# A change to a kernel

A Trainium2 kernel in Tile for eight cores. Each change is traced through the code before it is run; then its result is given, and at the end why.

## The inputs

From the reference program:

~~~python
kernel_name = 'mk_flamingo_gated_d1_seqx_r8_f49a71'
~~~

The reference program's inputs, by name, type and shape, before any split over the cores:

~~~text
x: bfloat16 [32, 64, 128]
ctx_1024: bfloat16 [32, 64, 128]
g_xattn: bfloat16 [1]
g_ffn: bfloat16 [1]
L0_xattn_wq: bfloat16 [128, 128]
L0_xattn_bq: bfloat16 [128]
L0_xattn_wk: bfloat16 [128, 128]
L0_xattn_bk: bfloat16 [128]
L0_xattn_wv: bfloat16 [128, 128]
L0_xattn_bv: bfloat16 [128]
L0_xattn_wo: bfloat16 [128, 128]
L0_xattn_bo: bfloat16 [128]
L0_ffn_Wr: bfloat16 [128, 8]
L0_ffn_br: bfloat16 [8]
L0_ffn_Wg: bfloat16 [8, 128, 512]
L0_ffn_Wu: bfloat16 [8, 128, 512]
L0_ffn_Wd: bfloat16 [8, 512, 128]
~~~

## The kernel

This version passes the check below.

~~~python
from concourse import mybir
BF = mybir.dt.bfloat16
F32 = mybir.dt.float32
ALU = mybir.AluOpType
ACT = mybir.ActivationFunctionType
AX = mybir.AxisListType
ET = mybir.EngineType
E_ = 8
D = 128
H = 512
SCALE = 8 ** -0.5
NEG = -3.0e38
def input_shard_spec():
    mesh = ("core_a", "core_b", "hbm")
    return {"x": (mesh, None, None), "ctx_1024": (mesh, None, None)}
def kernel(tc, ins, outs):
    nc = tc.nc
    out = outs[0]
    V, S, G, T, SP = nc.vector, nc.scalar, nc.gpsimd, nc.tensor, nc.sync
    with tc.sbuf_pool(name="c", bufs=1) as cp, tc.sbuf_pool(name="h", bufs=3) as hp_, tc.psum_pool(
        name="big", bufs=4
    ) as pb, tc.psum_pool(name="pm", bufs=4) as pm, tc.manual_schedule(
        engines={ET.PE, ET.Activation, ET.DVE, ET.Pool}
    ):
        x_sb = cp.tile([128, 2, D], BF, name="x_sb")
        c_sb = cp.tile([128, 2, D], BF, name="c_sb")
        wq = cp.tile([128, D], BF, name="wq")
        wk = cp.tile([128, D], BF, name="wk")
        wv = cp.tile([128, D], BF, name="wv")
        wo = cp.tile([128, D], BF, name="wo")
        bqk = cp.tile([128, 2], BF, name="bqk")
        rows = cp.tile([1, 2, D], BF, name="rows")
        bc = cp.tile([128, 10], BF, name="bc")
        wr_sb = cp.tile([128, E_], BF, name="wr_sb")
        wg = cp.tile([128, E_, H], BF, name="wg")
        wu = cp.tile([128, E_, H], BF, name="wu")
        wd = cp.tile([128, E_, 4, D], BF, name="wd")
        S.preload_act_table_set("exp_and_others")
        SP.dma_start(out=x_sb[:], in_=ins["x"].rearrange("(t s) q d -> (s q) t d", t=2))
        SP.dma_start(out=c_sb[:], in_=ins["ctx_1024"].rearrange("(t s) q d -> (s q) t d", t=2))
        SP.dma_start(out=wk[:], in_=ins["L0_xattn_wk"][:, :])
        SP.dma_start(out=bqk[:, 1:2], in_=ins["L0_xattn_bk"][:].unsqueeze(1))
        SP.dma_start(out=wq[:], in_=ins["L0_xattn_wq"][:, :])
        SP.dma_start(out=wv[:], in_=ins["L0_xattn_wv"][:, :])
        SP.dma_start(out=wo[:], in_=ins["L0_xattn_wo"][:, :])
        SP.dma_start(out=wr_sb[:], in_=ins["L0_ffn_Wr"][:, :])
        SP.dma_start(out=rows[0:1, 1, :], in_=ins["L0_xattn_bo"][:].unsqueeze(0))
        SP.dma_start(out=bc[:, 8:9], in_=ins["g_xattn"][:].unsqueeze(0).to_broadcast([128, 1]))
        SP.dma_start(out=bc[:, 9:10], in_=ins["g_ffn"][:].unsqueeze(0).to_broadcast([128, 1]))
        SP.dma_start(out=bc[:, 0:8], in_=ins["L0_ffn_br"][:].unsqueeze(0).to_broadcast([128, 8]))
        def load_w(which, e):
            s = slice(e, e + 2)
            if which == "d":
                SP.dma_start(out=wd[:, s, :, :], in_=ins["L0_ffn_Wd"][s].rearrange("e (p c) d -> p e c d", c=4))
            else:
                dst, src = (wg, "L0_ffn_Wg") if which == "g" else (wu, "L0_ffn_Wu")
                SP.dma_start(out=dst[:, s, :], in_=ins[src][s].rearrange("e d h -> d e h"))
        for w, e in (("g", 0), ("g", 2), ("u", 0), ("g", 4), ("g", 6), ("u", 2), ("d", 0), ("u", 4), ("d", 2), ("u", 6), ("d", 4), ("d", 6)):
            load_w(w, e)
        ident = cp.tile([128, 128], BF, name="ident")
        identf = cp.tile([128, 128], F32, name="identf")
        maskn = cp.tile([128, 64], BF, name="maskn")
        maskt = cp.tile([128, 64], BF, name="maskt")
        id64x = cp.tile([128, 64, 8], BF, name="id64x")
        kmask = cp.tile([128, 8], F32, name="kmask")
        kmx = cp.tile([128, 8, 64], BF, name="kmx")
        blk = cp.tile([128, 128], BF, name="blk")
        ones = cp.tile([1, 128], BF, name="ones")
        om = cp.tile([128, 128], BF, name="om")
        mhalf = cp.tile([128, 1], F32, name="mhalf")
        vx = cp.tile([128, 2, 16, 9], BF, name="vx")
        V.memset(ident[:], 1.0)
        V.memset(maskn[:], 0.0)
        V.memset(maskt[:], 0.0)
        V.memset(mhalf[:], -0.5)
        V.memset(blk[:], 0.0)
        V.memset(blk[0:64, 0:64], 1.0)
        V.memset(blk[64:128, 64:128], 1.0)
        V.memset(ones[:], 1.0)
        G.affine_select(out=ident[:], in_=ident[:], pattern=[[-1, 128]], compare_op=ALU.is_equal, fill=0.0, base=0, channel_multiplier=1)
        for m, sg_ in ((maskn, 1), (maskt, -1)):
            for h in range(2):
                sl = slice(64 * h, 64 * h + 64)
                G.affine_select(out=m[sl, :], in_=m[sl, :], pattern=[[-sg_, 64]], compare_op=ALU.is_ge, fill=NEG, base=0, channel_multiplier=sg_)
        G.dma_start(out=bqk[:, 0:1], in_=ins["L0_xattn_bq"][:].unsqueeze(1))
        G.dma_start(out=rows[0:1, 0, :], in_=ins["L0_xattn_bv"][:].unsqueeze(0))
        V.tensor_tensor(
            out=id64x[:], in0=ident[:, 0:64].unsqueeze(2).to_broadcast([128, 64, 8]),
            in1=ident[:, 64:128].unsqueeze(2).to_broadcast([128, 64, 8]), op=ALU.add,
        )
        V.tensor_reduce(out=kmask[:], in_=ident[:].rearrange("p (r h j) -> p h r j", r=2, j=8), axis=AX.XY, op=ALU.max)
        V.tensor_copy(out=kmx[:], in_=kmask[:].unsqueeze(2).to_broadcast([128, 8, 64]))
        smat = {}
        stm = {}
        def score_bank(t, b):
            z = pb.tile([128, 8, 64], F32, name=f"s{t}{b}", tag="big")
            T.matmul(out=z[:], lhsT=ident[:], rhs=maskn[:].unsqueeze(1).to_broadcast([128, 8, 64]), start=True, stop=False, skip_group_check=True)
            smat[t, b] = z
        def score_t_bank(t, b):
            z = pb.tile([128, 64, 8], F32, name=f"st{t}{b}", tag="big")
            T.matmul(out=z[:], lhsT=ident[:], rhs=maskt[:].unsqueeze(2).to_broadcast([128, 64, 8]), start=True, stop=False, skip_group_check=True)
            stm[t, b] = z
        xn = cp.tile([128, 2, D], BF, name="xn")
        st = cp.tile([128, 2, 6], F32, name="st")
        mv = cp.tile([128, 2, 2], F32, name="mv")
        rs = cp.tile([128, 2, 1], F32, name="rs")
        wT = cp.tile([128, 4, 128], BF, name="wT")
        cT = cp.tile([128, 2, 128], BF, name="cT")
        xnT = cp.tile([128, 2, 128], BF, name="xnT")
        kb = cp.tile([128, 4, 64], BF, name="kb")
        kbig = cp.tile([128, 4, 8, 64], BF, name="kbig")
        qT = cp.tile([128, 2, 128], BF, name="qT")
        bqkf = cp.tile([128, 2], F32, name="bqkf")
        def ln_stats(t, src, st_, mv_, rs_):
            V.bn_stats(out=st_[:, t, :], in_=src)
            V.bn_aggr(out=mv_[:, t, :], in_=st_[:, t, :])
            V.tensor_scalar(out=rs_[:, t, :], in0=mv_[:, t, 1:2], scalar1=1e-5, scalar2=None, op0=ALU.add)
            G.tensor_tensor(out=rs_[:, t, :], in0=rs_[:, t, :], in1=mhalf[:], op=ALU.pow)
        def w_t(i, w):
            pw = pm.tile([128, 128], BF, name="pw", tag="m")
            T.transpose(out=pw[:], in_=w[:], identity=ident[:])
            S.copy(out=wT[:, i, :], in_=pw[:])
        def norm1(t):
            V.tensor_scalar(out=xn[:, t, :], in0=x_sb[:, t, :], scalar1=mv[:, t, 0:1], scalar2=rs[:, t, :], op0=ALU.subtract, op1=ALU.mult)
            pxn = pm.tile([128, 128], BF, name="pxn", tag="m")
            T.transpose(out=pxn[:], in_=xn[:, t, :], identity=ident[:])
            V.tensor_copy(out=xnT[:, t, :], in_=pxn[:])
        def q_proj(t):
            pq = pm.tile([128, 128], F32, name="pq", tag="m")
            T.matmul(out=pq[:], lhsT=wT[:, 1, :], rhs=xnT[:, t, :], start=True, stop=True)
            S.activation(out=qT[:, t, :], in_=pq[:], func=ACT.Identity, bias=bqkf[:, 0:1], scale=SCALE)
        def k_bias(t):
            S.activation(out=kb[:, 2 * t : 2 * t + 2], in_=pk[:, 2 * t : 2 * t + 2], func=ACT.Identity, bias=bqkf[:, 1:2])
        def k_mask(t, eng):
            ss = slice(2 * t, 2 * t + 2)
            eng.tensor_tensor(out=kbig[:, ss], in0=kb[:, ss].unsqueeze(2).to_broadcast([128, 2, 8, 64]), in1=kmx[:].unsqueeze(1).to_broadcast([128, 2, 8, 64]), op=ALU.mult)
        def scores(t):
            for s2 in range(2):
                for b in range(2):
                    r = slice(64 * b, 64 * b + 64)
                    T.matmul(
                        out=smat[t, b][64 * s2 : 64 * s2 + 64], lhsT=qT[r, t, 64 * s2 : 64 * s2 + 64],
                        rhs=kbig[r, 2 * t + s2, :, :], start=False, stop=True, skip_group_check=True,
                    )
        def scores_t(t):
            for hs in range(8):
                for s2 in range(2):
                    for b in range(2):
                        r = slice(64 * b, 64 * b + 64)
                        T.matmul(
                            out=stm[t, b][64 * s2 : 64 * s2 + 64, :, hs], lhsT=kbig[r, 2 * t + s2, hs, :],
                            rhs=qT[r, t, 64 * s2 : 64 * s2 + 64], start=False, stop=False, skip_group_check=True,
                        )
        score_bank(0, 0)
        score_bank(0, 1)
        score_t_bank(0, 0)
        score_t_bank(0, 1)
        ln_stats(0, x_sb[:, 0, :], st, mv, rs)
        pc = pm.tile([128, 2, 128], BF, name="pc", tag="m")
        for t in range(2):
            T.transpose(out=pc[:, t, :], in_=c_sb[:, t, :], identity=ident[:])
        V.tensor_copy(out=cT[:], in_=pc[:])
        w_t(0, wk)
        V.tensor_copy(out=bqkf[:, 1:2], in_=bqk[:, 1:2])
        pk = pm.tile([128, 4, 64], F32, name="pk", tag="m")
        T.matmul(out=pk[:], lhsT=wT[:, 0, :], rhs=cT[:].rearrange("p a (b c) -> p (a b) c", c=64), start=True, stop=True)
        k_bias(0)
        w_t(1, wq)
        norm1(0)
        V.tensor_scalar(out=bqkf[:, 0:1], in0=bqk[:, 0:1], scalar1=SCALE, scalar2=None, op0=ALU.mult)
        k_mask(0, V)
        q_proj(0)
        k_bias(1)
        scores(0)
        ln_stats(1, x_sb[:, 1, :], st, mv, rs)
        k_mask(1, G)
        nmx = cp.tile([128, 2, 2, 8], BF, name="nmx")
        pT = {}
        def softmax(t, b):
            V.tensor_reduce(out=nmx[:, t, b, :], in_=smat[t, b][:], axis=AX.X, op=ALU.max, negate=True)
            dg = hp_.tile([128, 64, 8], BF, name="dg")
            V.tensor_tensor(out=dg[:], in0=id64x[:], in1=nmx[:, t, b, :].unsqueeze(1).to_broadcast([128, 64, 8]), op=ALU.mult)
            T.matmul(out=stm[t, b][:], lhsT=blk[:], rhs=dg[:], start=False, stop=True, skip_group_check=True)
            p = cp.tile([128, 8, 64], BF, name=f"p{t}{b}")
            S.activation(out=p[:], in_=stm[t, b][:].rearrange("p a c -> p c a"), func=ACT.Exp)
            pT[t, b] = p
        def attend(t):
            po = pm.tile([128, 16, 9], F32, name="po", tag="m")
            for b in range(2):
                for hs in range(8):
                    for s2 in range(2):
                        r = slice(64 * s2, 64 * s2 + 64)
                        T.matmul(out=po[r, 8 * b + hs, :], lhsT=pT[t, b][r, hs, :], rhs=vx[r, t, 8 * b + hs, :], start=True, stop=True)
            return po
        x1 = cp.tile([128, 2, D], F32, name="x1")
        wrc = cp.tile([128, E_], F32, name="wrc")
        ri = cp.tile([128, 2, 16, 1], F32, name="ri")
        on = cp.tile([128, 2, 128], BF, name="on")
        oT = cp.tile([128, 2, 128], BF, name="oT")
        st2 = cp.tile([128, 2, 6], F32, name="st2")
        mv2 = cp.tile([128, 2, 2], F32, name="mv2")
        rs2 = cp.tile([128, 2, 1], F32, name="rs2")
        xn2 = cp.tile([128, 2, D], BF, name="xn2")
        xn2T = cp.tile([128, 2, 128], BF, name="xn2T")
        x1T = cp.tile([128, 2, 128], F32, name="x1T")
        xsT = cp.tile([128, 2, E_, 128], BF, name="xsT")
        gbs = cp.tile([128, E_, 128], BF, name="gbs")
        lg = cp.tile([128, 2, E_], F32, name="lg")
        m8 = cp.tile([128, 2, 8], F32, name="m8")
        ex = cp.tile([128, 2, E_], F32, name="ex")
        sm = cp.tile([128, 2, 1], F32, name="sm")
        gt = cp.tile([128, 2, E_], BF, name="gt")
        def o_norm(t, po):
            V.reciprocal(out=ri[:, t], in_=po[:, :, 8:9])
            V.tensor_tensor(out=on[:, t, :].rearrange("p (h c) -> p h c", c=8), in0=po[:, :, 0:8], in1=ri[:, t].to_broadcast([128, 16, 8]), op=ALU.mult)
        def o_trans(t):
            pot = pm.tile([128, 128], BF, name="pot", tag="m")
            T.transpose(out=pot[:], in_=on[:, t, :], identity=ident[:])
            S.copy(out=oT[:, t, :], in_=pot[:])
        def o_proj(t):
            pa = pm.tile([128, 128], F32, name="pa", tag="m")
            T.matmul(out=pa[:], lhsT=ones[0:1, :], rhs=rows[0:1, 1, :], start=True, stop=False)
            T.matmul(out=pa[:], lhsT=oT[:, t, :], rhs=wT[:, 3, :], start=False, stop=True)
            V.scalar_tensor_tensor(out=x1[:, t, :], in0=pa[:], scalar=tg[:, 0:1], in1=x_sb[:, t, :], op0=ALU.mult, op1=ALU.add)
        def x1_trans(t):
            px1 = pm.tile([128, 128], F32, name="px1", tag="m")
            T.transpose(out=px1[:], in_=x1[:, t, :], identity=identf[:])
            S.copy(out=x1T[:, t, :], in_=px1[:])
        def norm2(t):
            V.tensor_scalar(out=xn2[:, t, :], in0=x1[:, t, :], scalar1=mv2[:, t, 0:1], scalar2=rs2[:, t, :], op0=ALU.subtract, op1=ALU.mult)
            pn2 = pm.tile([128, 128], BF, name="pn2", tag="m")
            T.transpose(out=pn2[:], in_=xn2[:, t, :], identity=ident[:])
            V.tensor_copy(out=xn2T[:, t, :], in_=pn2[:])
        prs = {}
        def logits(t):
            prs[t] = pr = pm.tile([128, E_], F32, name="pr", tag="m")
            T.matmul(out=pr[:], lhsT=x1T[:, t, :], rhs=wrc[:], start=True, stop=True)
        def route(t):
            pr = prs[t]
            V.scalar_tensor_tensor(out=lg[:, t, :], in0=pr[:], scalar=rs2[:, t, :], in1=bc[:, 0:8], op0=ALU.mult, op1=ALU.add)
            V.max(out=m8[:, t, :], in_=lg[:, t, :])
            V.tensor_scalar(out=sm[:, t, :], in0=m8[:, t, 0:1], scalar1=m8[:, t, 1:2], scalar2=-0.5, op0=ALU.add, op1=ALU.mult)
        def route2(t):
            S.activation(out=ex[:, t, :], in_=lg[:, t, :], func=ACT.Tanh, bias=sm[:, t, :])
            V.tensor_scalar(out=ex[:, t, :], in0=ex[:, t, :], scalar1=1.0, scalar2=tg[:, 2:3], op0=ALU.add, op1=ALU.mult)
            V.scalar_tensor_tensor(out=gt[:, t, :], in0=lg[:, t, :], scalar=m8[:, t, 1:2], in1=ex[:, t, :], op0=ALU.is_ge, op1=ALU.mult)
        def gates(t, eh):
            es = slice(4 * eh, 4 * eh + 4)
            pg = pm.tile([128, 4, 128], F32, name="pg", tag="m")
            for e in range(4):
                T.matmul(out=pg[:, e, :], lhsT=gt[:, t, 4 * eh + e : 4 * eh + e + 1].to_broadcast([128, 128]), rhs=ident[:], start=True, stop=True)
            xb = xn2T[:, t, :].unsqueeze(1).to_broadcast([128, 4, 128])
            if t == 0:
                V.tensor_tensor(out=xsT[:, t, es, :], in0=pg[:], in1=xb, op=ALU.mult)
            else:
                S.copy(out=gbs[:, es, :], in_=pg[:])
                G.tensor_tensor(out=xsT[:, t, es, :], in0=gbs[:, es, :], in1=xb, op=ALU.mult)
        sgs = {}
        hhs = {}
        pys = {}
        every = [cp.tile([128, 8, D], BF, name=f"every{t}") for t in range(2)]
        mine = [cp.tile([128, D], BF, name=f"mine{t}") for t in range(2)]
        def gate_proj(t, e):
            wge = wg[:, e, :].rearrange("p (m c) -> p c m", c=4)
            g = pb.tile([128, 4, 128], F32, name="g", tag="big")
            for c in range(4):
                T.matmul(out=g[:, c, :], lhsT=wge[:, c, :], rhs=xn2T[:, t, :], start=True, stop=True)
            sg = hp_.tile([128, 4, 128], BF, name="sg", bufs=8)
            S.activation(out=sg[:], in_=g[:], func=ACT.Silu)
            sgs[t, e] = sg
        def up_proj(t, e):
            wue = wu[:, e, :].rearrange("p (m c) -> p c m", c=4)
            u = pb.tile([128, 4, 128], F32, name="u", tag="big")
            for c in range(4):
                T.matmul(out=u[:, c, :], lhsT=wue[:, c, :], rhs=xsT[:, t, e, :], start=True, stop=True)
            hh = hp_.tile([128, 4, 128], BF, name="hh")
            V.tensor_tensor(out=hh[:], in0=sgs[t, e][:], in1=u[:], op=ALU.mult)
            hhs[t, e] = hh
        def down_proj(t, e):
            if e == 0:
                pys[t] = pm.tile([128, D], F32, name="py", tag="m")
            for c in range(4):
                T.matmul(out=pys[t][:], lhsT=hhs[t, e][:, c, :], rhs=wd[:, e, c, :], start=e == 0 and c == 0, stop=e == E_ - 1 and c == 3)
        w_t(2, wv)
        w_t(3, wo)
        scores_t(0)
        V.memset(om[:], 1.0 / 128)
        softmax(0, 0)
        V.memset(vx[:, :, :, 8], 1.0)
        V.tensor_copy(out=identf[:], in_=ident[:])
        norm1(1)
        softmax(0, 1)
        pv = pm.tile([128, 2, 128], F32, name="pv", tag="m")
        T.matmul(out=pv[:], lhsT=ones[0:1, :], rhs=rows[0:1, 0:1, :].to_broadcast([1, 2, 128]), start=True, stop=False, skip_group_check=True)
        for t in range(2):
            T.matmul(out=pv[:, t, :], lhsT=cT[:, t, :], rhs=wT[:, 2, :], start=False, stop=t == 1, skip_group_check=True)
        S.copy(out=vx[:, :, :, 0:8], in_=pv[:].rearrange("p t (a c) -> p t a c", c=8))
        q_proj(1)
        score_bank(1, 0)
        score_bank(1, 1)
        scores(1)
        pwr = pm.tile([128, E_], F32, name="pwr", tag="m")
        T.matmul(out=pwr[:], lhsT=om[:], rhs=wr_sb[:], start=True, stop=True)
        V.tensor_sub(out=wrc[:], in0=wr_sb[:], in1=pwr[:])
        po0 = attend(0)
        score_t_bank(1, 0)
        score_t_bank(1, 1)
        scores_t(1)
        tg = cp.tile([128, 3], F32, name="tg")
        S.activation(out=tg[:, 0:2], in_=bc[:, 8:10], func=ACT.Tanh)
        softmax(1, 0)
        o_norm(0, po0)
        o_trans(0)
        softmax(1, 1)
        o_proj(0)
        V.tensor_scalar(out=tg[:, 2:3], in0=tg[:, 1:2], scalar1=0.5, scalar2=None, op0=ALU.mult)
        x1_trans(0)
        S.preload_act_table_set("silu_and_others")
        ln_stats(0, x1[:, 0, :], st2, mv2, rs2)
        logits(0)
        po1 = attend(1)
        norm2(0)
        gate_proj(0, 0)
        route(0)
        o_norm(1, po1)
        o_trans(1)
        route2(0)
        gate_proj(0, 1)
        o_proj(1)
        gates(0, 0)
        x1_trans(1)
        ln_stats(1, x1[:, 1, :], st2, mv2, rs2)
        gate_proj(0, 2)
        up_proj(0, 0)
        gate_proj(0, 3)
        logits(1)
        up_proj(0, 1)
        norm2(1)
        gates(0, 1)
        gate_proj(0, 4)
        route(1)
        route2(1)
        up_proj(0, 2)
        down_proj(0, 0)
        gates(1, 0)
        gates(1, 1)
        units = [(t, e) for t in range(2) for e in range(E_)]
        with tc.collective(replica_groups=[list(range(8))], shared_outs=[e[:] for e in every], sems=2) as cc:
            for n in range(1, 16):
                if n + 4 < 16:
                    gate_proj(*units[n + 4])
                if n + 2 < 16:
                    up_proj(*units[n + 2])
                down_proj(*units[n])
                t, e = units[n]
                if e == E_ - 1:
                    V.tensor_tensor(out=mine[t][:], in0=pys[t][:], in1=x1[:, t, :], op=ALU.add)
                    cc.remote_dma_broadcast_einops(every[t][:], mine[t][:], remote_sem=cc.sems[t], repeat="R p f -> S p R f")
            for t in range(2):
                cc.wait_inc(cc.sems[t], 16, acquire=[every[t][:]])
        ov = out.rearrange("(r t s) q d -> t (s q) r d", r=8, t=2)
        for t in range(2):
            SP.dma_start(out=ov[t], in_=every[t][:])
~~~

## The check

Each version is built for the chip and then run in the instruction-level simulator with its race detector on. The run must end, and the outputs must be finite and agree with the reference within bounds. A version can fail by a data race, a semaphore race, a deadlock, NaN or inf, wrong values, a read of memory that it has not written, or a refusal by the build. The simulator fills memory that was never written with NaN and refuses most reads of bytes that still belong to an earlier tile. Tile gives a tile its slot at its first write; tiles of one tag take their slots in the order in which the code first writes them, while other ready work may be reordered; a deadlock over slots is found when the kernel is built.

## Change 1, to the kernel above

~~~diff
--- before.py
+++ after.py
@@ -114,84 +114,97 @@
         def ln_stats(t, src, st_, mv_, rs_):
             V.bn_stats(out=st_[:, t, :], in_=src)
             V.bn_aggr(out=mv_[:, t, :], in_=st_[:, t, :])
-            V.tensor_scalar(out=rs_[:, t, :], in0=mv_[:, t, 1:2], scalar1=1e-5, scalar2=None, op0=ALU.add)
-            G.tensor_tensor(out=rs_[:, t, :], in0=rs_[:, t, :], in1=mhalf[:], op=ALU.pow)
+            G.scalar_tensor_tensor(out=rs_[:, t, :], in0=mv_[:, t, 1:2], scalar=1e-5, in1=mhalf[:], op0=ALU.add, op1=ALU.pow)
         def w_t(i, w):
             pw = pm.tile([128, 128], BF, name="pw", tag="m")
             T.transpose(out=pw[:], in_=w[:], identity=ident[:])
             S.copy(out=wT[:, i, :], in_=pw[:])
         def norm1(t):
             V.tensor_scalar(out=xn[:, t, :], in0=x_sb[:, t, :], scalar1=mv[:, t, 0:1], scalar2=rs[:, t, :], op0=ALU.subtract, op1=ALU.mult)
+        def xn_trans(t):
             pxn = pm.tile([128, 128], BF, name="pxn", tag="m")
             T.transpose(out=pxn[:], in_=xn[:, t, :], identity=ident[:])
-            V.tensor_copy(out=xnT[:, t, :], in_=pxn[:])
+            if t == 0:
+                V.tensor_copy(out=xnT[:, t, :], in_=pxn[:])
+            else:
+                S.copy(out=xnT[:, t, :], in_=pxn[:])
+        def warm(n):
+            pz = pm.tile([128, 512], F32, name="pz", tag="m")
+            T.matmul(out=pz[:, 0:n], lhsT=ident[:], rhs=kmx[:].rearrange("p a b -> p (a b)")[:, 0:n], start=True, stop=True)
         def q_proj(t):
             pq = pm.tile([128, 128], F32, name="pq", tag="m")
             T.matmul(out=pq[:], lhsT=wT[:, 1, :], rhs=xnT[:, t, :], start=True, stop=True)
             S.activation(out=qT[:, t, :], in_=pq[:], func=ACT.Identity, bias=bqkf[:, 0:1], scale=SCALE)
         def k_bias(t):
             S.activation(out=kb[:, 2 * t : 2 * t + 2], in_=pk[:, 2 * t : 2 * t + 2], func=ACT.Identity, bias=bqkf[:, 1:2])
-        def k_mask(t, eng):
-            ss = slice(2 * t, 2 * t + 2)
-            eng.tensor_tensor(out=kbig[:, ss], in0=kb[:, ss].unsqueeze(2).to_broadcast([128, 2, 8, 64]), in1=kmx[:].unsqueeze(1).to_broadcast([128, 2, 8, 64]), op=ALU.mult)
-        def scores(t):
+        def k_mask(eng, ss):
+            n = ss.stop - ss.start
+            eng.tensor_tensor(out=kbig[:, ss], in0=kb[:, ss].unsqueeze(2).to_broadcast([128, n, 8, 64]), in1=kmx[:].unsqueeze(1).to_broadcast([128, n, 8, 64]), op=ALU.mult)
+        def scores(t, b):
+            r = slice(64 * b, 64 * b + 64)
             for s2 in range(2):
-                for b in range(2):
-                    r = slice(64 * b, 64 * b + 64)
-                    T.matmul(
-                        out=smat[t, b][64 * s2 : 64 * s2 + 64], lhsT=qT[r, t, 64 * s2 : 64 * s2 + 64],
-                        rhs=kbig[r, 2 * t + s2, :, :], start=False, stop=True, skip_group_check=True,
-                    )
-        def scores_t(t):
+                T.matmul(
+                    out=smat[t, b][64 * s2 : 64 * s2 + 64], lhsT=qT[r, t, 64 * s2 : 64 * s2 + 64],
+                    rhs=kbig[r, 2 * t + s2, :, :], start=False, stop=True, skip_group_check=True,
+                )
+        def scores_t(t, b):
+            r = slice(64 * b, 64 * b + 64)
             for hs in range(8):
                 for s2 in range(2):
-                    for b in range(2):
-                        r = slice(64 * b, 64 * b + 64)
-                        T.matmul(
-                            out=stm[t, b][64 * s2 : 64 * s2 + 64, :, hs], lhsT=kbig[r, 2 * t + s2, hs, :],
-                            rhs=qT[r, t, 64 * s2 : 64 * s2 + 64], start=False, stop=False, skip_group_check=True,
-                        )
+                    T.matmul(
+                        out=stm[t, b][64 * s2 : 64 * s2 + 64, :, hs], lhsT=kbig[r, 2 * t + s2, hs, :],
+                        rhs=qT[r, t, 64 * s2 : 64 * s2 + 64], start=False, stop=False, skip_group_check=True,
+                    )
         score_bank(0, 0)
         score_bank(0, 1)
         score_t_bank(0, 0)
         score_t_bank(0, 1)
         ln_stats(0, x_sb[:, 0, :], st, mv, rs)
+        ln_stats(1, x_sb[:, 1, :], st, mv, rs)
         pc = pm.tile([128, 2, 128], BF, name="pc", tag="m")
         for t in range(2):
             T.transpose(out=pc[:, t, :], in_=c_sb[:, t, :], identity=ident[:])
         V.tensor_copy(out=cT[:], in_=pc[:])
         w_t(0, wk)
+        warm(512)
         V.tensor_copy(out=bqkf[:, 1:2], in_=bqk[:, 1:2])
         pk = pm.tile([128, 4, 64], F32, name="pk", tag="m")
         T.matmul(out=pk[:], lhsT=wT[:, 0, :], rhs=cT[:].rearrange("p a (b c) -> p (a b) c", c=64), start=True, stop=True)
         k_bias(0)
         w_t(1, wq)
         norm1(0)
-        V.tensor_scalar(out=bqkf[:, 0:1], in0=bqk[:, 0:1], scalar1=SCALE, scalar2=None, op0=ALU.mult)
-        k_mask(0, V)
+        warm(128)
+        xn_trans(0)
+        G.tensor_scalar(out=bqkf[:, 0:1], in0=bqk[:, 0:1], scalar1=SCALE, scalar2=None, op0=ALU.mult)
+        k_mask(V, slice(0, 2))
         q_proj(0)
         k_bias(1)
-        scores(0)
-        ln_stats(1, x_sb[:, 1, :], st, mv, rs)
-        k_mask(1, G)
+        k_mask(G, slice(3, 4))
+        norm1(1)
+        scores(0, 0)
+        scores(0, 1)
+        xn_trans(1)
+        k_mask(V, slice(2, 3))
         nmx = cp.tile([128, 2, 2, 8], BF, name="nmx")
         pT = {}
-        def softmax(t, b):
+        dgs = {}
+        def row_max(t, b):
             V.tensor_reduce(out=nmx[:, t, b, :], in_=smat[t, b][:], axis=AX.X, op=ALU.max, negate=True)
-            dg = hp_.tile([128, 64, 8], BF, name="dg")
+            dgs[t, b] = dg = hp_.tile([128, 64, 8], BF, name="dg")
             V.tensor_tensor(out=dg[:], in0=id64x[:], in1=nmx[:, t, b, :].unsqueeze(1).to_broadcast([128, 64, 8]), op=ALU.mult)
-            T.matmul(out=stm[t, b][:], lhsT=blk[:], rhs=dg[:], start=False, stop=True, skip_group_check=True)
+        def sub_exp(t, b):
+            T.matmul(out=stm[t, b][:], lhsT=blk[:], rhs=dgs[t, b][:], start=False, stop=True, skip_group_check=True)
             p = cp.tile([128, 8, 64], BF, name=f"p{t}{b}")
             S.activation(out=p[:], in_=stm[t, b][:].rearrange("p a c -> p c a"), func=ACT.Exp)
             pT[t, b] = p
-        def attend(t):
-            po = pm.tile([128, 16, 9], F32, name="po", tag="m")
-            for b in range(2):
-                for hs in range(8):
-                    for s2 in range(2):
-                        r = slice(64 * s2, 64 * s2 + 64)
-                        T.matmul(out=po[r, 8 * b + hs, :], lhsT=pT[t, b][r, hs, :], rhs=vx[r, t, 8 * b + hs, :], start=True, stop=True)
-            return po
+        pos = {}
+        def attend(t, b):
+            if b == 0:
+                pos[t] = pm.tile([128, 16, 9], F32, name="po", tag="m")
+            for hs in range(8):
+                for s2 in range(2):
+                    r = slice(64 * s2, 64 * s2 + 64)
+                    T.matmul(out=pos[t][r, 8 * b + hs, :], lhsT=pT[t, b][r, hs, :], rhs=vx[r, t, 8 * b + hs, :], start=True, stop=True)
         x1 = cp.tile([128, 2, D], F32, name="x1")
         wrc = cp.tile([128, E_], F32, name="wrc")
         ri = cp.tile([128, 2, 16, 1], F32, name="ri")
@@ -210,50 +223,60 @@
         ex = cp.tile([128, 2, E_], F32, name="ex")
         sm = cp.tile([128, 2, 1], F32, name="sm")
         gt = cp.tile([128, 2, E_], BF, name="gt")
-        def o_norm(t, po):
+        def o_norm(t):
+            po = pos[t]
             V.reciprocal(out=ri[:, t], in_=po[:, :, 8:9])
             V.tensor_tensor(out=on[:, t, :].rearrange("p (h c) -> p h c", c=8), in0=po[:, :, 0:8], in1=ri[:, t].to_broadcast([128, 16, 8]), op=ALU.mult)
         def o_trans(t):
             pot = pm.tile([128, 128], BF, name="pot", tag="m")
             T.transpose(out=pot[:], in_=on[:, t, :], identity=ident[:])
             S.copy(out=oT[:, t, :], in_=pot[:])
+        pas = {}
         def o_proj(t):
             pa = pm.tile([128, 128], F32, name="pa", tag="m")
             T.matmul(out=pa[:], lhsT=ones[0:1, :], rhs=rows[0:1, 1, :], start=True, stop=False)
             T.matmul(out=pa[:], lhsT=oT[:, t, :], rhs=wT[:, 3, :], start=False, stop=True)
+            pas[t] = pa
+        def add_attn(t):
+            pa = pas[t]
             V.scalar_tensor_tensor(out=x1[:, t, :], in0=pa[:], scalar=tg[:, 0:1], in1=x_sb[:, t, :], op0=ALU.mult, op1=ALU.add)
         def x1_trans(t):
             px1 = pm.tile([128, 128], F32, name="px1", tag="m")
             T.transpose(out=px1[:], in_=x1[:, t, :], identity=identf[:])
-            S.copy(out=x1T[:, t, :], in_=px1[:])
+            if t == 0:
+                V.tensor_copy(out=x1T[:, t, :], in_=px1[:])
+            else:
+                S.copy(out=x1T[:, t, :], in_=px1[:])
         def norm2(t):
             V.tensor_scalar(out=xn2[:, t, :], in0=x1[:, t, :], scalar1=mv2[:, t, 0:1], scalar2=rs2[:, t, :], op0=ALU.subtract, op1=ALU.mult)
+        def xn2_trans(t):
             pn2 = pm.tile([128, 128], BF, name="pn2", tag="m")
             T.transpose(out=pn2[:], in_=xn2[:, t, :], identity=ident[:])
             V.tensor_copy(out=xn2T[:, t, :], in_=pn2[:])
         prs = {}
+        mk = cp.tile([128, 2, E_], F32, name="mk")
         def logits(t):
             prs[t] = pr = pm.tile([128, E_], F32, name="pr", tag="m")
             T.matmul(out=pr[:], lhsT=x1T[:, t, :], rhs=wrc[:], start=True, stop=True)
-        def route(t):
-            pr = prs[t]
-            V.scalar_tensor_tensor(out=lg[:, t, :], in0=pr[:], scalar=rs2[:, t, :], in1=bc[:, 0:8], op0=ALU.mult, op1=ALU.add)
+        def route_l(t):
+            V.scalar_tensor_tensor(out=lg[:, t, :], in0=prs[t][:], scalar=rs2[:, t, :], in1=bc[:, 0:8], op0=ALU.mult, op1=ALU.add)
+        def route_m(t):
             V.max(out=m8[:, t, :], in_=lg[:, t, :])
             V.tensor_scalar(out=sm[:, t, :], in0=m8[:, t, 0:1], scalar1=m8[:, t, 1:2], scalar2=-0.5, op0=ALU.add, op1=ALU.mult)
-        def route2(t):
             S.activation(out=ex[:, t, :], in_=lg[:, t, :], func=ACT.Tanh, bias=sm[:, t, :])
-            V.tensor_scalar(out=ex[:, t, :], in0=ex[:, t, :], scalar1=1.0, scalar2=tg[:, 2:3], op0=ALU.add, op1=ALU.mult)
-            V.scalar_tensor_tensor(out=gt[:, t, :], in0=lg[:, t, :], scalar=m8[:, t, 1:2], in1=ex[:, t, :], op0=ALU.is_ge, op1=ALU.mult)
-        def gates(t, eh):
-            es = slice(4 * eh, 4 * eh + 4)
+            V.tensor_scalar(out=mk[:, t, :], in0=lg[:, t, :], scalar1=m8[:, t, 1:2], scalar2=tg[:, 2:3], op0=ALU.is_ge, op1=ALU.mult)
+        def route_g(t):
+            V.scalar_tensor_tensor(out=gt[:, t, :], in0=ex[:, t, :], scalar=1.0, in1=mk[:, t, :], op0=ALU.add, op1=ALU.mult)
+        def gates(t, e0, n):
+            es = slice(e0, e0 + n)
             pg = pm.tile([128, 4, 128], F32, name="pg", tag="m")
-            for e in range(4):
-                T.matmul(out=pg[:, e, :], lhsT=gt[:, t, 4 * eh + e : 4 * eh + e + 1].to_broadcast([128, 128]), rhs=ident[:], start=True, stop=True)
-            xb = xn2T[:, t, :].unsqueeze(1).to_broadcast([128, 4, 128])
+            for e in range(n):
+                T.matmul(out=pg[:, e, :], lhsT=gt[:, t, e0 + e : e0 + e + 1].to_broadcast([128, 128]), rhs=ident[:], start=True, stop=True)
+            xb = xn2T[:, t, :].unsqueeze(1).to_broadcast([128, n, 128])
             if t == 0:
-                V.tensor_tensor(out=xsT[:, t, es, :], in0=pg[:], in1=xb, op=ALU.mult)
+                V.tensor_tensor(out=xsT[:, t, es, :], in0=pg[:, 0:n], in1=xb, op=ALU.mult)
             else:
-                S.copy(out=gbs[:, es, :], in_=pg[:])
+                S.copy(out=gbs[:, es, :], in_=pg[:, 0:n])
                 G.tensor_tensor(out=xsT[:, t, es, :], in0=gbs[:, es, :], in1=xb, op=ALU.mult)
         sgs = {}
         hhs = {}
@@ -268,89 +291,117 @@
             sg = hp_.tile([128, 4, 128], BF, name="sg", bufs=8)
             S.activation(out=sg[:], in_=g[:], func=ACT.Silu)
             sgs[t, e] = sg
+        def up_mul(t, e):
+            hh = hp_.tile([128, 4, 128], BF, name="hh")
+            V.tensor_tensor(out=hh[:], in0=sgs[t, e][:], in1=us[t, e][:], op=ALU.mult)
+            hhs[t, e] = hh
+        us = {}
         def up_proj(t, e):
             wue = wu[:, e, :].rearrange("p (m c) -> p c m", c=4)
             u = pb.tile([128, 4, 128], F32, name="u", tag="big")
             for c in range(4):
                 T.matmul(out=u[:, c, :], lhsT=wue[:, c, :], rhs=xsT[:, t, e, :], start=True, stop=True)
-            hh = hp_.tile([128, 4, 128], BF, name="hh")
-            V.tensor_tensor(out=hh[:], in0=sgs[t, e][:], in1=u[:], op=ALU.mult)
-            hhs[t, e] = hh
+            us[t, e] = u
         def down_proj(t, e):
             if e == 0:
                 pys[t] = pm.tile([128, D], F32, name="py", tag="m")
             for c in range(4):
                 T.matmul(out=pys[t][:], lhsT=hhs[t, e][:, c, :], rhs=wd[:, e, c, :], start=e == 0 and c == 0, stop=e == E_ - 1 and c == 3)
+        row_max(0, 0)
+        scores_t(0, 0)
+        scores_t(0, 1)
+        q_proj(1)
         w_t(2, wv)
         w_t(3, wo)
-        scores_t(0)
-        V.memset(om[:], 1.0 / 128)
-        softmax(0, 0)
         V.memset(vx[:, :, :, 8], 1.0)
-        V.tensor_copy(out=identf[:], in_=ident[:])
-        norm1(1)
-        softmax(0, 1)
         pv = pm.tile([128, 2, 128], F32, name="pv", tag="m")
         T.matmul(out=pv[:], lhsT=ones[0:1, :], rhs=rows[0:1, 0:1, :].to_broadcast([1, 2, 128]), start=True, stop=False, skip_group_check=True)
         for t in range(2):
             T.matmul(out=pv[:, t, :], lhsT=cT[:, t, :], rhs=wT[:, 2, :], start=False, stop=t == 1, skip_group_check=True)
         S.copy(out=vx[:, :, :, 0:8], in_=pv[:].rearrange("p t (a c) -> p t a c", c=8))
-        q_proj(1)
+        sub_exp(0, 0)
         score_bank(1, 0)
+        scores(1, 0)
+        row_max(0, 1)
         score_bank(1, 1)
-        scores(1)
+        scores(1, 1)
+        sub_exp(0, 1)
+        row_max(1, 0)
+        attend(0, 0)
+        tg = cp.tile([128, 3], F32, name="tg")
+        S.activation(out=tg[:, 0:2], in_=bc[:, 8:10], func=ACT.Tanh)
+        score_t_bank(1, 0)
+        scores_t(1, 0)
+        attend(0, 1)
+        sub_exp(1, 0)
+        V.tensor_reduce(out=nmx[:, 1, 1, :], in_=smat[1, 1][:], axis=AX.X, op=ALU.max, negate=True)
+        o_norm(0)
+        dgs[1, 1] = hp_.tile([128, 64, 8], BF, name="dg")
+        V.tensor_tensor(out=dgs[1, 1][:], in0=id64x[:], in1=nmx[:, 1, 1, :].unsqueeze(1).to_broadcast([128, 64, 8]), op=ALU.mult)
+        score_t_bank(1, 1)
+        scores_t(1, 1)
+        o_trans(0)
+        V.memset(om[:], 1.0 / 128)
+        V.tensor_copy(out=identf[:], in_=ident[:])
+        sub_exp(1, 1)
+        S.preload_act_table_set("silu_and_others")
         pwr = pm.tile([128, E_], F32, name="pwr", tag="m")
         T.matmul(out=pwr[:], lhsT=om[:], rhs=wr_sb[:], start=True, stop=True)
+        o_proj(0)
+        add_attn(0)
         V.tensor_sub(out=wrc[:], in0=wr_sb[:], in1=pwr[:])
-        po0 = attend(0)
-        score_t_bank(1, 0)
-        score_t_bank(1, 1)
-        scores_t(1)
-        tg = cp.tile([128, 3], F32, name="tg")
-        S.activation(out=tg[:, 0:2], in_=bc[:, 8:10], func=ACT.Tanh)
-        softmax(1, 0)
-        o_norm(0, po0)
-        o_trans(0)
-        softmax(1, 1)
-        o_proj(0)
+        ln_stats(0, x1[:, 0, :], st2, mv2, rs2)
+        x1_trans(0)
         V.tensor_scalar(out=tg[:, 2:3], in0=tg[:, 1:2], scalar1=0.5, scalar2=None, op0=ALU.mult)
-        x1_trans(0)
-        S.preload_act_table_set("silu_and_others")
-        ln_stats(0, x1[:, 0, :], st2, mv2, rs2)
+        attend(1, 0)
         logits(0)
-        po1 = attend(1)
+        attend(1, 1)
+        route_l(0)
         norm2(0)
+        route_m(0)
+        xn2_trans(0)
+        o_norm(1)
         gate_proj(0, 0)
-        route(0)
-        o_norm(1, po1)
+        route_g(0)
+        gate_proj(0, 1)
         o_trans(1)
-        route2(0)
-        gate_proj(0, 1)
-        o_proj(1)
-        gates(0, 0)
-        x1_trans(1)
-        ln_stats(1, x1[:, 1, :], st2, mv2, rs2)
+        gates(0, 0, 2)
+        gates(0, 2, 2)
         gate_proj(0, 2)
         up_proj(0, 0)
+        o_proj(1)
+        up_mul(0, 0)
+        add_attn(1)
+        gates(0, 4, 4)
         gate_proj(0, 3)
+        x1_trans(1)
+        up_proj(0, 1)
+        ln_stats(1, x1[:, 1, :], st2, mv2, rs2)
+        up_mul(0, 1)
         logits(1)
-        up_proj(0, 1)
+        down_proj(0, 0)
+        gate_proj(0, 4)
+        route_l(1)
         norm2(1)
-        gates(0, 1)
-        gate_proj(0, 4)
-        route(1)
-        route2(1)
+        route_m(1)
+        xn2_trans(1)
         up_proj(0, 2)
-        down_proj(0, 0)
-        gates(1, 0)
-        gates(1, 1)
+        route_g(1)
+        up_mul(0, 2)
+        gates(1, 0, 4)
+        down_proj(0, 1)
+        gate_proj(0, 5)
+        up_proj(0, 3)
+        up_mul(0, 3)
+        gates(1, 4, 4)
         units = [(t, e) for t in range(2) for e in range(E_)]
         with tc.collective(replica_groups=[list(range(8))], shared_outs=[e[:] for e in every], sems=2) as cc:
-            for n in range(1, 16):
+            for n in range(2, 16):
                 if n + 4 < 16:
                     gate_proj(*units[n + 4])
                 if n + 2 < 16:
                     up_proj(*units[n + 2])
+                    up_mul(*units[n + 2])
                 down_proj(*units[n])
                 t, e = units[n]
                 if e == E_ - 1:
~~~

### Trace

1. Hunks in order.
- `ln_stats`: two operations become one `G.scalar_tensor_tensor` on `rs_`.
- `norm1` loses its transpose to `xn_trans` (tag "m"). `warm` adds tile `pz` (tag "m").
- `k_mask` takes a slice of `kbig`. `scores` and `scores_t` go per bank `b`.
- `bqkf[:, 0:1]` moves to G.
- `softmax` splits into `row_max` and `sub_exp` (`dg`, 3 slots). `attend` splits by `b`.
- `o_proj`/`add_attn`, `norm2`/`xn2_trans` and `route_l`/`route_m`/`route_g` split, with new tile `mk`.
- `gates(t, e0, n)` takes a width. `up_proj` splits off `up_mul` (`us`, `hh`).
- The main sequence is reordered, and the loop starts at n=2.

2. New Pool operation: `in0=mv_[:, t, 1:2], scalar=1e-5, in1=mhalf[:], op0=ALU.add, op1=ALU.pow`. Is an operand in PSUM? No: `mv`, `mv2`, `mhalf` and `rs` are all `cp` tiles in SBUF and F32, and each operand taken from them is [128,1]. The result is (var+1e-5)^(-0.5), the old value. The old code already ran `pow` on G with `mhalf`, and `V.memset(mhalf[:], -0.5)` comes earlier. Whether this instruction form is accepted on Pool the Trainium skill does not say; no printed line denies it. This remains a small residual risk.

3. `G.tensor_scalar` on `bqkf[:, 0:1]` reads `bqk[:, 0:1]`, which `G.dma_start` fills earlier. Both operands are in SBUF. Its reader, the `q_proj(0)` activation, is written later. V writes only column 1, so the columns are disjoint.

4. `warm(512)` reads `kmx` flattened to 512 bf16 columns, written by `V.tensor_copy(out=kmx[:]...` far above. `pz` is 512 × 4 = 2048 bytes, one bank. Nobody reads `pz`; can its slot stay taken? The release depends on all accessors, and the matmul is the only one, so the slot comes back when it ends.

5. Tag "m" has 4 slots, and the engines run in written order. First writes run pc, pw, pz, pk, pw, pz, pxn0, pq0, pxn1, pq1, pw, pw, pv, po0, pot0, pwr, pa0, px1, pr0, po1, pn2.
`pk` stays live from the fourth write to `k_bias(1)`, which S runs after the `qT` activation of `pq0`. Would `pq0`, the eighth, have to take `pk`'s slot? Under a strict rotation it would, and S would then block itself. Allocation is from a free pool, though. By the point of `pq0`, pc, pw, pz, pw, pz and pxn0 have all had their last accessors written, so three slots can be had without `pk`. Every wait points to an earlier line.

6. Later "m" tiles. `po0` spans `attend(0,0)` to `o_norm(0)` with no other "m" tile started between. `pwr` overlaps `pa0` until `tensor_sub`, two live. `pr0` and `po1` overlap, then pn2 starts after `route_l(0)`. `pr1` overlaps py0 until `route_l(1)`; then py0, pn2 and one pg at a time. `py1` starts at n=8, after `mine[0]` at n=7 read py0. The maximum is under 4.

7. Tag "big" starts with s00, s01, st00 and st01, all four slots. s10 comes after `row_max(0, 0)` read s00 and `sub_exp(0, 0)` read st00. s11 comes after `row_max(0, 1)`. st10 comes after `sub_exp(0, 1)` and `row_max(1, 0)`. st11 comes after the explicit reduce of s11. Then g and u tiles: u(0,0) is live beside g(0,2) at most until `up_mul(0, 0)`, before `gate_proj(0, 3)`. No cycle.

8. Hp pool. `dg`: each is consumed by its `sub_exp` before a fourth is needed; at most two are live. `hh`: hh0 and hh1 are made before `down_proj(0, 0)`, hh2 before `down_proj(0, 1)`, then hh3. At n=2, hh4 makes three live (2, 3, 4), exactly 3 slots, and `down_proj` of unit 2 frees one before hh5. In the middle, n=7 makes hh9 with 7, 8, 9 live. At n=14 and 15 nothing is made.

9. Coverage of the loop. Gate units 0..5 are made before it, and n=2 makes 6; n=11 makes 15. Up units 0..3 come before it, n=2 makes 4, n=13 makes 15. Down 0 and 1 come before it, 2..15 within. All 16 units occur once each, and `pys[0]` starts at e=0 and stops at e=7.

10. PSUM accumulation. `score_bank` starts with `start=True` over the whole bank; then `scores(t, b)` adds with `start=False` in halves. The skill's PSUM page says a first matmul clears bits of its bank and quadrants only, so other banks' starts do no harm. For a given `b` the rows are fixed at 64b, so both s2 matmuls into one bank share a row tile. Different row tiles meet only in `attend`, where s2 also selects different output quadrants, which that page treats as separate for collisions. `po` matmuls accumulate nothing, so repeated starts are harmless.

11. `kbig` coverage: V writes 0:2, G writes 3:4, V writes 2:3. All follow the `k_bias` that fills their `kb` and precede `scores(1, ...)`, which reads 2 and 3. With n=1 the broadcast shape is [128,1,8,64] on both operands.

12. Moved reads. `q_proj(1)` follows `xn_trans(1)`. `wT[2]` and `wT[3]` precede `pv` and `o_proj`. Both parts of `vx` precede `attend(0, 0)`. `om` precedes `pwr`, `identf` precedes `x1_trans(0)`, `wrc` precedes `logits(0)`. `tg[:, 0:2]` precedes `add_attn(0)`, and `tg[:, 2:3]` precedes `route_m(0)`. `us = {}` is bound before the first call of `up_mul`.

13. Routing values. Formerly (tanh+1)·tg times (lg ≥ second maximum); now `mk` = (lg ≥ second)·tg and `gt` = (ex+1)·mk. This is the same product. `mk` is written in `route_m`, before `route_g`.

14. Gates: (0,0,2), (0,2,2), (0,4,4) cover experts 0..7, and t=1 gets 0..3 and 4..7. `pg[:, 0:n]` reads only written columns. `up_proj(0, 1)` needs expert 1, `up_proj(0, 2)` and `(0, 3)` need the second call; all precede. `gbs` goes S then G as before.

15. Activation tables: the last `Exp`, in `sub_exp(1, 1)`, precedes the silu preload; the Tanh of `route_m` after it uses the set used before for Tanh. SBUF growth is `mk`, 64 bytes per partition.

16. Every added access is ordered by a line written earlier, and no fault stands. The riskiest is `pq0` beside the live `pk`, closed by the three other "m" slots whose last readers precede it. The Pool `scalar_tensor_tensor` is the remaining doubt. The forecast is a pass.

Verdict before the run: it passes the check (chance of passing: 83 in 100).

### Result

The version was refused by the build.

~~~text
ValueError: I-205: Engine Pool is invalid for TensorScalarPtr instruction. Must be DVE. A scalar_tensor_tensor runs only on the Vector engine (DVE), and the compiler refuses the program. Use nc.vector.scalar_tensor_tensor
~~~

## Trying a fix

The message says that a scalar_tensor_tensor, built as TensorScalarPtr, runs only on DVE and is invalid on Pool. The one such call on G is the line that change 1 put into `ln_stats`: `G.scalar_tensor_tensor(..., scalar=1e-5, in1=mhalf[:], op0=ALU.add, op1=ALU.pow)`. The first call, `ln_stats(0, x_sb[:, 0, :], st, mv, rs)`, is enough for the refusal. Step 2 left that instruction form as a doubt and did not settle it. The other scalar_tensor_tensor calls, in `add_attn`, `route_l` and `route_g`, are on V. A repair that stays on Pool must compute (variance + 1e-5) to the power -0.5 in forms that Pool takes. Splitting it into an add and the earlier `G.tensor_tensor` power keeps both on Pool, so the Vector queue stays relieved of the add, as the change intended.

~~~diff
--- before.py
+++ after.py
@@ -115,5 +115,6 @@
             V.bn_stats(out=st_[:, t, :], in_=src)
             V.bn_aggr(out=mv_[:, t, :], in_=st_[:, t, :])
-            G.scalar_tensor_tensor(out=rs_[:, t, :], in0=mv_[:, t, 1:2], scalar=1e-5, in1=mhalf[:], op0=ALU.add, op1=ALU.pow)
+            G.tensor_scalar(out=rs_[:, t, :], in0=mv_[:, t, 1:2], scalar1=1e-5, scalar2=None, op0=ALU.add)
+            G.tensor_tensor(out=rs_[:, t, :], in0=rs_[:, t, :], in1=mhalf[:], op=ALU.pow)
         def w_t(i, w):
             pw = pm.tile([128, 128], BF, name="pw", tag="m")
~~~

No scalar_tensor_tensor is left on Pool, and the power has the form that the passing kernel used. The dependency between the two Pool operations on `rs_` is tracked by Tile, and no tile is added. The new add rests on Pool accepting `tensor_scalar` with an immediate, as the `bqkf` line of the change does too. The early refusal may also have hidden a fault in the reordered slots, but the counts in the trace leave room. A pass is expected. Chance of passing: 85 in 100.

The patched version passed the check.

The run confirms that the build accepts the split pair on Pool and that the rest of change 1 passes with it, though the patched version was not run on a chip. The patch cures the fault for the check: the refused instruction is gone. It gives up the fusion into one Pool instruction but keeps the add off Vector. No other `scalar_tensor_tensor` is on `G`, so no further place needs mending.

## Why change 1 failed

The deciding rule is which engine takes the instruction, and it comes from the build's message. Shapes, memory spaces and order play no part. Before the change, `ln_stats` put the add in a `V.tensor_scalar` and only the power on `G`, as a `G.tensor_tensor`, so no `scalar_tensor_tensor` was issued on GpSimd.

On a chip. The build refuses this version, so no program exists and nothing reaches a chip.

The trace in hindsight. Step 2 checked memory, shape, arithmetic and the write of `mhalf`, but left the engine question at "no printed line denies it". Its evidence was that the old code already ran `pow` on `G`; that was a `G.tensor_tensor`, a different instruction, and proves nothing for the fused one. The printed code gave a hint, not a proof: every `scalar_tensor_tensor` of the passing kernel is on `V`. Step 16 repeated the doubt, yet its "no fault stands" and its forecast of a pass were false. It ranked the slot of `pq0` above the doubt; the patched version passed with that slot order unchanged.

Step 5 lists the first write of `pr0` before that of `po1`, but `attend(1, 0)` is written before `logits(0)`, so `po1` comes first. The two overlap either way, and the refusal does not turn on it.

To carry over. When a change fuses two operations into one `scalar_tensor_tensor`, check that the engine it is issued on accepts that instruction: the build takes it only on the Vector engine, and a `tensor_tensor` with the same ALU operation on GpSimd is no evidence for it.
